# A change to a kernel

A Trainium2 kernel in raw Bass. Each change is traced through the code before it is run; then its result is given, and at the end why.

## The inputs

From the reference program:

~~~python
kernel_name = 'mk_xattn_ffn_d1_seqx_r4_8eb517'
~~~

The reference program's inputs, by name, type and shape:

~~~text
x: float32 [16, 256, 256]
ctx_1024: float32 [16, 256, 256]
L0_xattn_Wq1: float32 [256, 512]
L0_xattn_Wk1: float32 [256, 512]
L0_xattn_Wv1: float32 [256, 512]
L0_xattn_Wk2: float32 [256, 512]
L0_xattn_Wv2: float32 [256, 512]
L0_xattn_Wo: float32 [512, 256]
L0_xattn_bo: float32 [256]
L0_ffn_shared_w1: float32 [512, 256]
L0_ffn_shared_w2: float32 [256, 512]
L0_ffn_expert_w1: float32 [8, 512, 256]
L0_ffn_expert_w2: float32 [8, 256, 512]
L0_ffn_router_w: float32 [8, 256]
L0_ffn_ln_gamma: float32 [256]
L0_ffn_ln_beta: float32 [256]
~~~

## The kernel

This version passes the check below. Parts that the changes do not touch are left out, as marked.

~~~python
from contextlib import ExitStack
import concourse.bass as bass
from concourse import mybir
F32 = mybir.dt.float32
F16 = mybir.dt.float16
F32R = mybir.dt.float32r
I32 = mybir.dt.int32
U32 = mybir.dt.uint32
ALU = mybir.AluOpType
ACT = mybir.ActivationFunctionType
AX = mybir.AxisListType
P = 128
B, T, D = 16, 256, 256
HEADS, DH = 8, 64
INNER = HEADS * DH
KEYS = 2 * T
DC = D // P
IC = INNER // P
TB = T // P
KB = KEYS // P
UNITS = TB * HEADS
E, FW = 8, 512
FC = FW // P
EPS = 1e-5
QSCALE = DH ** -0.5
HSCALE = 16.0
RSCALE = 64.0
WSCALE = 64.0
TILES = B * TB
SLOTS = TILES + E - 1
RING = 8
OUTS = 4
ABSENT = 8192
FC_CTX, V2, FC_X, V3, Q0, Q1, K0, K1, K2, K3, V0, QUANT, V1 = range(13)
FRONT_AT = {0: FC_CTX, 2: V2, 3: FC_X, 5: V3, 6: Q0, 8: Q1, 9: K0, 10: K1, 11: K2, 12: K3, 13: V0, 14: QUANT, 15: V1}
FRONT = 13
SPLIT = 12
OT0, WO0, OT1, WO1, HT, UP0, UP1, DOWN = range(8)
TAIL_AT = {3: OT0, 4: WO0, 6: OT1, 7: WO1, 10: HT, 13: UP0, 14: UP1}
DOWN_AT = 2
TAIL = 8
HT_AT = next(u for u in TAIL_AT if TAIL_AT[u] == HT)
# ... lines 43 to 52 stand in the diff
def xattn_ffn(nc, x, ctx_in, wq1, wk1, wv1, wk2, wv2, wo, bo, sw1, sw2, ew1, ew2, router_w, gamma, beta, out):
    rows = nc.dram_tensor("rows", [B * T, 2 * D], F32, kind="Internal").ap()
    with ExitStack() as ctx:
        def sb(name, shape, dt):
            return ctx.enter_context(nc.sbuf_tensor(name, shape, dt))
        def bank(name):
            return ctx.enter_context(nc.psum_tensor(name, [P, 512], F32))
        def sem(name):
            return ctx.enter_context(nc.semaphore(name))
        ident = sb("ident", [P, P], F32)
# ... lines 63 to 66 left out
        minus_half = sb("minus_half", [P, TB], F32)
# ... lines 68 to 74 left out
        up_scale = sb("up_scale", [P, E + 1, FC], F32)
# ... lines 76 to 79 left out
        bo_row = sb("bo_row", [P, D], F32)
        rw_hi = sb("rw_hi", [P, DC, E], F16)
        rw_lo = sb("rw_lo", [P, DC, E], F16)
        x_in = sb("x_in", [P, TB, D], F32)
        c_in = sb("c_in", [P, TB, D], F32)
        x1 = sb("x1", [P, TB, D], F32)
        st1 = sb("st1", [P, TB, 6], F32)
        mv1 = sb("mv1", [P, TB, 2], F32)
        ve1 = sb("ve1", [P, TB], F32)
        rs1 = sb("rs1", [P, TB], F32)
        neg_mean1 = sb("neg_mean1", [P, TB], F32)
# ... lines 91 to 100 stand in the diff
        w_abs = sb("w_abs", [P, FC], F32)
# ... lines 102 to 111 stand in the diff
        ot_hi = sb("ot_hi", [P, IC, P], F16)
        ot_lo = sb("ot_lo", [P, IC, P], F16)
        xb = sb("xb", [P, TB, D], F32)
        x2 = sb("x2", [P, TB, D], F32)
        st2 = sb("st2", [P, TB, 6], F32)
        mv2 = sb("mv2", [P, TB, 2], F32)
        ve2 = sb("ve2", [P, TB], F32)
        rs2 = sb("rs2", [P, TB], F32)
        neg_mean2 = sb("neg_mean2", [P, TB], F32)
        shift2 = sb("shift2", [P, TB], F32)
        row = sb("row", [P, TB, 2 * D], F32)
        ht = sb("ht", [P, DC, T], F32)
        ht_hi = sb("ht_hi", [P, DC, T], F16)
        ht_lo = sb("ht_lo", [P, DC, T], F16)
        logits = sb("logits", [P, TILES, E], F32)
        th = sb("th", [P, 2, T], F32)
        gate = [sb(f"gate{i}", [P, 2, T], F32) for i in range(2)]
        g_hi = sb("g_hi", [P, FC, T], F16)
# ... lines 130 to 137 stand in the diff
        const_ready = sem("const_ready")
        weights_in = [sem(f"weights_in{i}") for i in range(6)]
# ... lines 140 to 145 left out
        prep_free = sem("prep_free")
        rw_hi_ready = sem("rw_hi_ready")
        diag_ready = sem("diag_ready")
        x_loaded = sem("x_loaded")
        c_loaded = sem("c_loaded")
        stats1 = sem("stats1")
        var1 = sem("var1")
        ve1_ready = sem("ve1_ready")
        rs1_ready = sem("rs1_ready")
        shift1_ready = sem("shift1_ready")
        x1_ready = sem("x1_ready")
# ... lines 157 to 164 stand in the diff
        scale_ready = sem("scale_ready")
        half_ready = sem("half_ready")
        half_up_ready = sem("half_up_ready")
        sign_ready = sem("sign_ready")
        tern_ready = sem("tern_ready")
        tern_moved = sem("tern_moved")
# ... lines 171 to 179 stand in the diff
        t_full = sem("t_full")
        route_full = sem("route_full")
# ... lines 182 to 185 left out
        xr_loaded = sem("xr_loaded")
        xb_ready = sem("xb_ready")
# ... lines 188 to 190 left out
        ve2_ready = sem("ve2_ready")
        rs2_ready = sem("rs2_ready")
        shift2_ready = sem("shift2_ready")
        hn_ready = sem("hn_ready")
        h_hi_ready = sem("h_hi_ready")
        h_lo_ready = sem("h_lo_ready")
        th_ready = sem("th_ready")
        gate_ready = sem("gate_ready")
        gated = sem("gated")
        g_hi_ready = sem("g_hi_ready")
        g_lo_ready = sem("g_lo_ready")
        shared_ready = sem("shared_ready")
        r_ready = sem("r_ready")
        rows_stored = sem("rows_stored")
# ... lines 205 to 232 left out
        def at_least(eng, s, value):
            if isinstance(value, int) and value <= 0:
                return
            eng.wait_ge(s, value)
# ... lines 237 to 251 left out
        def is_static(b):
            return isinstance(b, int)
        def has_front(b):
            return not is_static(b) or b + 1 < B
        def has_attention(b):
            return not is_static(b) or 0 <= b < B
        def has_tail(b):
            return not is_static(b) or 1 <= b <= B
        def has_down(b):
            return not is_static(b) or b >= 2
        def units_of(b):
            return range(UNITS)
        def matrix_of(f):
            return 1 if is_static(f) and f == 0 else f + 2
        def split_product(o, pairs):
            terms = [t for (lh, ll, rh, rl) in pairs for t in ((lh, rh), (lh, rl), (ll, rh))]
            for n, (l, r) in enumerate(terms):
                mm = nc.tensor.matmul(o, l, r, start=(n == 0), stop=(n == len(terms) - 1))
            return mm
        x_v = x.rearrange("b (t p) d -> b p t d", p=P)
        c_v = ctx_in.rearrange("b (t p) d -> b p t d", p=P)
        rows_v = rows.rearrange("(b t p) d -> b p t d", p=P, t=TB)
        ew1_v = ew1.rearrange("e (c p) d -> e p c d", p=P)
        ew2_v = ew2.rearrange("e (c p) f -> e p c f", p=P)
        raw_up = w_raw[:, :].rearrange("p (c d) -> p c d", c=FC)
        raw_down = w_raw[:, :].rearrange("p (c f) -> p c f", c=DC)
        fb2 = [a[:, :].rearrange("p (c t) -> p c t", c=2) for a in FB]
        fb_heads = [a[:, :].rearrange("p (h d) -> p h d", h=HEADS) for a in FB]
# ... lines 280 to 287 stand in the diff
            return ap.rearrange(form).bitcast(F32)
        map_columns = TILES * 2 * SLOTS
# ... lines 290 to 296 stand in the diff
            room[1] -= n
            return room[0][:, room[1]:room[1] + n]
        scale_terms = piece(SLOTS * FC * E).rearrange("p (c a e) -> p c a e", a=SLOTS, c=FC)
        score_e, hot, exps, incl, counts, place = (piece(TILES * E).rearrange("p (t e) -> p t e", e=E) for _ in range(6))
        steps32 = piece(E * TILES).rearrange("p (e t) -> p e t", e=E)
# ... lines 302 to 310 left out
        p_hi, p_lo = (piece(TILES // 2).bitcast(F16) for _ in range(2))
        iota_lane = x_in[:, 0, 0:P]
        iota_tile = x_in[:, 0, P:P + SLOTS]
        iota_tiles128 = x_in[:, 1, 0:TILES]
        iota_tile1 = x_in[:, 1, 32:32 + TILES]
# ... lines 316 to 329 stand in the diff
        g_rows = [g_ring[:, i, :] for i in range(RING)]
        iota_expert = iota_lane[:, 0:E]
        e_htf = [ht[:, :, 0:P], ht[:, :, P:2 * P]]
        e_hth = [ht_hi[:, :, 0:P], ht_hi[:, :, P:2 * P]]
        e_htl = [ht_lo[:, :, 0:P], ht_lo[:, :, P:2 * P]]
# ... lines 335 to 342 stand in the diff
        @block.sync
        def _(sp):
            sp.dma_start(c_in[:, :, :], c_v[0]).then_inc(c_loaded, 16)
            sp.dma_start(x_in[:, :, :], x_v[0]).then_inc(x_loaded, 16)
# ... lines 347 to 349 left out
            sp.dma_start(raw_up, sw1.rearrange("(c p) d -> p c d", p=P)).then_inc(raw_loaded, 16)
            sp.dma_start(landing[5].rearrange("p (c n) -> p c n", c=IC),
                         wo.rearrange("(c p) n -> p c n", p=P)).then_inc(weights_in[5], 16)
            sp.dma_start(rw_raw, router_w).then_inc(rw_in, 16)
            sp.dma_start(bo_raw, bo.rearrange("(a n) -> a n", a=1)).then_inc(bo_in, 16)
# ... lines 355 to 396 stand in the diff
            g = nc.gpsimd
            g.memset(ident[:, :], 0.0).then_inc(const_ready, 1)
# ... lines 399 to 402 left out
            g.memset(minus_half[:, :], -0.5).then_inc(const_ready, 1)
# ... lines 404 to 409 left out
            def number_lines():
                pool.wait_ge(x1_ready, B)
                g.iota(iota_lane, [[1, P]], base=0, channel_multiplier=0,
                       allow_small_or_imprecise_dtypes=True).then_inc(iota_ready, 1)
                g.iota(iota_tile, [[1, SLOTS]], base=0, channel_multiplier=0,
                       allow_small_or_imprecise_dtypes=True).then_inc(iota_ready, 1)
                g.iota(iota_tiles128, [[P, TILES]], base=0, channel_multiplier=0,
                       allow_small_or_imprecise_dtypes=True).then_inc(iota_ready, 1)
                g.iota(iota_tile1, [[1, TILES]], base=1, channel_multiplier=0,
                       allow_small_or_imprecise_dtypes=True).then_inc(iota_ready, 1)
                g.iota(iota_down, [[-1, E]], base=E, channel_multiplier=0,
                       allow_small_or_imprecise_dtypes=True).then_inc(iota_ready, 1)
                g.iota(iota_p, [[1, 1]], base=0, channel_multiplier=1,
                       allow_small_or_imprecise_dtypes=True).then_inc(iota_ready, 1)
# ... lines 424 to 474 stand in the diff
            pool.wait_ge(table_ready, 1)
            def gather(a):
                if a >= RING:
                    pool.wait_ge(e_out, a - RING + 1)
                g.indirect_dma_start(out=g_rows[a % RING], out_offset=None, in_=rows,
                                     in_offset=bass.IndirectOffsetOnAxis(ap=slot_idx[:, a:a + 1], axis=0),
                                     bounds_check=B * T - 1, oob_is_err=False).then_inc(gathered[a % RING], 16)
            for a in range(RING):
                gather(a)
            for a in range(SLOTS):
                pool.wait_ge(e_out, a + 1)
                g.indirect_dma_start(out=out, out_offset=bass.IndirectOffsetOnAxis(ap=slot_idx[:, a:a + 1], axis=0),
                                     in_=e_res[a % OUTS], in_offset=None,
                                     bounds_check=B * T - 1, oob_is_err=False).then_inc(stored[a % OUTS], 16)
                if a + RING < SLOTS:
                    gather(a + RING)
            for i in range(OUTS):
                pool.wait_ge(stored[i], 16 * len(range(i, SLOTS, OUTS)))
        @block.scalar
        def _(act):
            a_ = nc.scalar.activation
# ... lines 496 to 510 left out
            def prep_act(j):
                if j == SHARED_UP:
                    ternary_move((prep_full, j + 1), E, False, tb16, prep_free)
                elif j == ROUTER_W:
                    act.wait_ge(prep_full, j + 1)
                    tbr = TBK[:, 0:DC * E].rearrange("p (c e) -> p c e", c=DC)
                    a_(rw_hi[:, :, :], tbr, ACT.Copy, scale=RSCALE).then_inc(rw_hi_ready, 1)
                elif j == BIAS:
                    act.wait_ge(prep_full, j + 1)
                    a_(bo_row[:, :], TBK[:, 0:D], ACT.Copy).then_inc(prep_free, 1)
                elif j == SHARED_DOWN:
                    ternary_move((prep_full, j + 1), E, True, tb16, prep_free)
                else:
                    act.wait_ge(prep_full, j + 1)
                    a_(shared_row[:, :], TBK[:, 0:D], ACT.Copy).then_inc(prep_free, 1)
                    act.wait_ge(gb_in, 32)
                    act.wait_ge(half_up_ready, 1)
            def front_hi(b, par, e, j):
                f, fp = b + 1, 1 - par
                k = (j + fp) % 2
                if j == QUANT:
                    ternary_move((f_full, f * FRONT + QUANT + 1), e, fp == 1, fb16[k], tern_moved)
                    return
                act.wait_ge(f_full, f * FRONT + j + 1)
                if j in (FC_CTX, FC_X):
                    lo = T if j == FC_CTX else 0
                    a_(xt_hi[:, :, lo:lo + T], fb2[k], ACT.Copy).then_inc(f_hi, 1)
                elif j in (V0, V1, V2, V3):
# ... lines 539 to 553 stand in the diff
                last.then_inc(done, 1)
            def normalise_front(b):
                act.wait_ge(shift1_ready, b + 2)
                at_least(act, f_hi, (b + 1) * SPLIT)
                normalise([x1[:, 0, :], x1[:, 1, :]], x_in, rs1, shift1, x1_ready)
            def layernorm_tail(b):
                t = b - 1
                act.wait_ge(shift2_ready, t + 1)
                at_least(act, rows_stored, t * 16)
                normalise([row[:, 0, D:2 * D], row[:, 1, D:2 * D]], x2, rs2, shift2, hn_ready)
            def gate_hi(b, n):
                t = b - 1
                act.wait_ge(gated, t * 2 + n + 1)
                a_(g_hi[:, 2 * n:2 * n + 2, :], gate[n][:, :, :], ACT.Copy).then_inc(g_hi_ready, 1)
            def row_sums(n, down):
                cols, width = (DC, FW) if down else (FC, D)
                if is_static(n) and n < 3:
                    act.wait_ge(*((raw_by_pool, n * 16) if n else (raw_loaded, 16)))
                else:
                    act.wait_ge(raw_loaded, (n - 1) * 16)
# ... lines 574 to 578 left out
            def tail_act(b, j):
# ... lines 580 to 584 left out
                elif j == HT:
# ... lines 586 to 590 left out
                    a_(ht_hi[:, :, :], ht[:, :, :], ACT.Copy).then_inc(h_hi_ready, 1)
# ... lines 592 to 597 left out
            def body(b, par, e):
                for u in units_of(b):
                    g = b * UNITS + u
                    if is_static(b) and b == B and u == HT_AT + 3:
                        act.wait_ge(dve_step, 2)
                        a_(exps, exps, ACT.Exp, scale=1.0 / RSCALE).then_inc(exps_ready, 1)
# ... lines 604 to 611 left out
                    if is_static(b) and b == -1 and u < 6:
                        weight_hi(u)
# ... lines 614 to 630 stand in the diff
                        tail_act(b, TAIL_AT[u - 1])
                    if has_front(b) and u == SUMS_AT and not (is_static(b) and b <= 0):
                        row_sums(matrix_of(b + 1), par == 0)
                    if has_front(b) and u == NORM_X_AT:
# ... lines 635 to 675 left out
        def _(dve):
# ... lines 677 to 745 left out
            def stats_front(b):
                f = b + 1
                dve.wait_ge(x_loaded, (f + 1) * 16)
                for i in range(TB):
                    v.bn_stats(st1[:, i, :], x_in[:, i, :]).then_inc(stats1, 1)
            def variance_front(b):
# ... lines 752 to 756 left out
                v.tensor_scalar(ve1[:, :], mv1[:, :, 1], EPS, None, ALU.add).then_inc(ve1_ready, 1)
                v.tensor_scalar(neg_mean1[:, :], mv1[:, :, 0], -1.0, None, ALU.mult).then_inc(ve1_ready, 1)
            def front_lo(b, par, j):
                f, fp = b + 1, 1 - par
# ... lines 761 to 764 left out
                dve.wait_ge(f_hi, f * SPLIT + n + 1)
                if j in (FC_CTX, FC_X):
                    lo = T if j == FC_CTX else 0
                    v.tensor_tensor(xt_lo[:, :, lo:lo + T], fb2[k], xt_hi[:, :, lo:lo + T], ALU.subtract)\
                        .then_inc(f_lo, 1)
                elif j in (V0, V1, V2, V3):
                    jb = {V0: 0, V1: 1, V2: 2, V3: 3}[j]
                    v.scalar_tensor_tensor(v_st[fp][:, 1, jb, :, 0:DH], fb_heads[k], 1.0 / WSCALE,
# ... lines 773 to 784 stand in the diff
                v.reciprocal(inv_sum[:, :], sums[:, 4 * k:4 * k + 4]).then_inc(inv_ready, 1)
                dve.wait_ge(inv_ready, n + 1)
                dst = o_sb[:, k // 2, (k % 2) * 4 * DH:(k % 2 + 1) * 4 * DH].rearrange("p (h d) -> p h d", h=4)
                v.tensor_tensor(dst, o4[:, :, 0:DH], inv_sum[:, :].unsqueeze(2).broadcast_to([P, 4, DH]), ALU.mult)\
                    .then_inc(normed, 1)
# ... lines 790 to 794 left out
            def tail_dve(b, j):
                t = b - 1
                if j in (OT0, OT1):
                    dve.wait_ge(ot_hi_ready, t * 2 + (j == OT1) + 1)
                    v.tensor_tensor(ot_lo[:, :, :], TBK[:, :].rearrange("p (c t) -> p c t", c=IC),
                                    ot_hi[:, :, :], ALU.subtract).then_inc(ot_lo_ready, 1)
                elif j in (WO0, WO1):
                    i = int(j == WO1)
                    dve.wait_ge(t_full, t * TAIL + j + 1)
                    if i == 0:
                        dve.wait_ge(xb_ready, t + 1)
# ... lines 806 to 912 left out
            def body(b, par, e):
                for u in units_of(b):
# ... lines 915 to 919 left out
                    if is_static(b) and b == B and u == 14:
                        count_tokens()
                    if is_static(b) and b == B + 1 and u == 1:
# ... lines 923 to 930 stand in the diff
                        tail_dve(b - 1, DOWN)
                    if has_front(b) and u - 1 in FRONT_AT:
# ... lines 933 to 946 stand in the diff
                        if u == 1:
                            variance_front(b)
# ... lines 949 to 959 left out
            def split_lo(a, s):
                dve.wait_ge(e_ht_hi, a + 1)
                v.tensor_tensor(e_htl[s], e_htf[s], e_hth[s], ALU.subtract).then_inc(e_ht_lo, 1)
            def gate_up(a, s):
                dve.wait_ge(e_up_full, a + 1)
                sc = tile_scale[:, bass.ds(a, 1), :].rearrange("p a c -> p (a c)")
                v.tensor_tensor(e_up[s].rearrange("p (c t) -> p c t", c=FC),
                                PT[s][:, :].rearrange("p (c t) -> p c t", c=FC),
                                spread(sc, [P, FC, P], 2), ALU.mult).then_inc(e_u, 1)
# ... lines 969 to 1003 left out
        def _(pe):
# ... lines 1005 to 1029 left out
            def front_job(b, par, j):
# ... lines 1031 to 1041 left out
                if j in (FC_CTX, FC_X):
                    if j == FC_X:
                        pe.wait_ge(x1_ready, f + 1)
                    src = c_in if j == FC_CTX else x1
# ... lines 1046 to 1049 left out
                elif j in (V0, V1, V2, V3):
                    jb = {V0: 0, V1: 1, V2: 2, V3: 3}[j]
# ... lines 1052 to 1062 left out
                else:
                    cols = slice((j - K0) * P, (j - K0 + 1) * P)
                    for n, w in enumerate((WK1, WK2)):
                        last = split_product(fb2[k][:, n, :], [(w_hi[:, w, c, cols], w_lo[:, w, c, cols],
# ... lines 1067 to 1103 stand in the diff
                mm(S[0][:, 0:TILES * E], below16[:, :], hot16, start=True, stop=True)
                mm(S[1][:, 0:TILES * E], ones16[:, :], hot16, start=True, stop=True).then_inc(ranks_ready, 1)
            def route(src):
                for i in range(TB):
                    tok = slice(i * P, (i + 1) * P)
# ... lines 1109 to 1112 left out
            def tail_job(b, j):
# ... lines 1114 to 1119 left out
                if j in (OT0, OT1):
                    i = int(j == OT1)
                    pe.wait_ge(normed, t * 4 + 2 * i + 2)
# ... lines 1123 to 1141 left out
                elif j in (UP0, UP1):
                    if j == UP0:
                        pe.wait_ge(h_lo_ready, t + 1)
# ... lines 1145 to 1150 left out
                else:
                    pe.wait_ge(g_lo_ready, t * 2 + 2)
                    for i in range(TB):
                        tok = slice(i * P, (i + 1) * P)
                        for c in range(FC):
# ... lines 1156 to 1180 stand in the diff
                        tail_job(b - 1, DOWN)
                    if is_static(b) and b == B and u == HT_AT + 1:
                        pe.wait_ge(h_lo_ready, B)
                        route(FB[0]).then_inc(route_full, 1)
                    if is_static(b) and b == B and u == 13:
                        ranks()
                    if is_static(b) and b <= 0 and u in PREP_AT[b]:
# ... lines 1188 to 1195 stand in the diff
                for i in range(TILES):
                    last = mm(TBK[:, n * 2 * SLOTS:(n + 1) * 2 * SLOTS].rearrange("p (g a) -> p g a", g=2),
                              lane_hot[:, i, :], m[:, i, :, :], start=(i == 0), stop=(i == TILES - 1))
# ... lines 1199 to 1258 left out
~~~

## The check

Each version is built for the chip and then run in the instruction-level simulator with its race detector on. The run must end, and the outputs must be finite and agree with the reference within bounds. A version can fail by a data race, a semaphore race, a deadlock, NaN or inf, wrong values, a read of memory that it has not written, or a refusal by the build. The simulator fills memory that was never written with NaN and refuses most reads of bytes that still belong to an earlier tile.

## Change 1, to the kernel above

~~~diff
--- before.py
+++ after.py
@@ -43,10 +43,15 @@
 LATE = (99,)
 NORM_X_AT = 2
 NORM_H_AT = 9
-GATE_HI_AT = {14: 0}
+GATE_HI_AT = {15: 0}
 SUMS_AT = 1
 QUANTISE_AT = {4: 0, 7: 1, 10: 2}
 SHARED_Q = 2
+NU = B * UNITS
+LAG = 4
+PT_RING = 6
+PROBS_RING = 3
+HL_RING = 4
 ROUTER_W, BIAS, SHARED_UP, SHARED_DOWN, SHARED_ROW = range(5)
 PREP_AT = {-1: {6: ROUTER_W, 7: BIAS, 8: SHARED_UP}, 0: {4: SHARED_DOWN, 6: SHARED_ROW}}
 PREP = 5
@@ -91,10 +96,8 @@
         shift1 = sb("shift1", [P, TB], F32)
         xt_hi = sb("xt_hi", [P, DC, KEYS], F16)
         xt_lo = sb("xt_lo", [P, DC, KEYS], F16)
-        q_stage = [sb(f"q_stage{i}", [P, 2, 2, T], F16) for i in range(2)]
-        k_stage = [sb(f"k_stage{i}", [P, 2, KEYS], F16) for i in range(3)]
-        q_st = [sb(f"q_st{i}", [P, HEADS, 2, T], F16) for i in range(2)]
-        k_st = [sb(f"k_st{i}", [P, HEADS, KEYS], F16) for i in range(2)]
+        q_st = sb("q_st", [P, 2, 2, IC, T], F16)
+        k_st = [sb(f"k_st{i}", [P, 2, IC, KEYS], F16) for i in range(2)]
         v_st = [sb(f"v_st{i}", [P, 2, KB, HEADS, DH], F16) for i in range(2)]
         pause = sb("pause", [P, 1], F32)
         w_raw = sb("w_raw", [P, 1024], F32)
@@ -102,10 +105,10 @@
         w_half = sb("w_half", [P, 2, FC], F32)
         above = sb("above", [P, 1024], F16)
         under = sb("under", [P, 1024], F16)
-        probs = [sb(f"probs{i}", [P, KEYS], F32) for i in range(2)]
+        probs = [sb(f"probs{i}", [P, KEYS], F32) for i in range(PROBS_RING)]
         neg_max = sb("neg_max", [P, 4], F32)
-        pt_hi = [sb(f"pt_hi{i}", [P, KB, P], F16) for i in range(2)]
-        pt_lo = [sb(f"pt_lo{i}", [P, KB, P], F16) for i in range(2)]
+        p_split = [sb(f"p_split{i}", [P, 2, KEYS], F16) for i in range(HL_RING)]
+        pt = sb("pt", [P, PT_RING, 2 * KB, P], F16)
         sums = sb("sums", [P, UNITS], F32)
         inv_sum = sb("inv_sum", [P, 4], F32)
         o_sb = sb("o_sb", [P, TB, INNER], F32)
@@ -130,8 +133,8 @@
         g_lo = sb("g_lo", [P, FC, T], F16)
         rw_raw = gate[0][0:E, 0, :]
         bo_raw = gate[1][0:1, 0, :]
-        S = [bank("S0"), bank("S1")]
-        PT = [bank("PT0"), bank("PT1")]
+        S = [bank(f"S{i}") for i in range(4)]
+        PT = S[2:4]
         O = bank("O")
         FB = [bank("FB0"), bank("FB1")]
         TBK = bank("TBK")
@@ -157,8 +160,6 @@
         f_full = sem("f_full")
         f_hi = sem("f_hi")
         f_lo = sem("f_lo")
-        q_stacked = [sem("q_stacked0"), sem("q_stacked1")]
-        k_stacked = [sem(f"k_stacked{i}") for i in range(IC)]
         raw_loaded = sem("raw_loaded")
         raw_by_pool = sem("raw_by_pool")
         abs_ready = sem("abs_ready")
@@ -171,9 +172,9 @@
         scores_ready = sem("scores_ready")
         max_ready = sem("max_ready")
         probs_ready = sem("probs_ready")
-        pt_ready = sem("pt_ready")
-        pt_hi_ready = sem("pt_hi_ready")
-        pt_lo_ready = sem("pt_lo_ready")
+        p_hi_ready = sem("p_hi_ready")
+        p_lo_ready = sem("p_lo_ready")
+        pt_in = [sem(f"pt_in{i}") for i in range(PT_RING)]
         pv_done = sem("pv_done")
         inv_ready = sem("inv_ready")
         normed = sem("normed")
@@ -280,8 +281,8 @@
         fb16 = [a[:, :].bitcast(F16) for a in FB]
         tb16 = TBK[:, :].bitcast(F16)
         tb2 = TBK[:, :].rearrange("p (c t) -> p c t", c=2)
-        landing = [k_st[0][:, 0:4, :], k_st[0][:, 4:8, :], k_st[1][:, 0:4, :], k_st[1][:, 4:8, :],
-                   q_st[1][:, 0:4, :, :].rearrange("p h a t -> p h (a t)"), q_st[1][:, 4:8, :, :].rearrange("p h a t -> p h (a t)")]
+        landing = [k_st[0][:, 0, :, :], k_st[0][:, 1, :, :], k_st[1][:, 0, :, :], k_st[1][:, 1, :, :],
+                   v_st[1][:, 0, :, :, :].rearrange("p k h d -> p k (h d)"), v_st[1][:, 1, :, :, :].rearrange("p k h d -> p k (h d)")]
         landing = [a.rearrange("p a b -> p (a b)").bitcast(F32) for a in landing]
         diag = row[:, 0, 0:2 * P].rearrange("p (c t) -> p c t", c=DC)
         def as_floats(ap, form):
@@ -290,7 +291,7 @@
         spare = [as_floats(v_st[1][:, :, :, :, :], "p a b h t -> p (a b h t)"),
                  as_floats(v_st[0][:, :, :, :, :], "p a b h t -> p (a b h t)")[:, map_columns // 2:],
                  above[:, :].bitcast(F32), under[:, :].bitcast(F32)]
-        spare += [as_floats(a[:, :, :, :], "p c k t -> p (c k t)") for a in q_stage]
+        spare += [as_floats(a[:, :, :], "p a k -> p (a k)") for a in p_split[0:2]]
         spare = [[a, a.shape[1]] for a in spare]
         def piece(n):
             room = next(a for a in spare if a[1] >= n)
@@ -316,14 +317,14 @@
         iota_down = x_in[:, 1, 64:64 + E]
         iota_p = x_in[:, 1, 96:97]
         ones32 = x_in[:, 1, 128:128 + TILES]
-        lane_hot = q_st[0][:, :, :, :].rearrange("p a h t -> p (a h t)").rearrange("p (t l) -> p t l", l=P)
+        lane_hot = pt[:, 0:4, :, :].rearrange("p r k t -> p (r k) t")
         tile_hot = w_raw[:, :].bitcast(F16)[:, 0:TILES * SLOTS].rearrange("p (t a) -> p t a", a=SLOTS)
-        map_ids = q_st[1][:, :, :, :].rearrange("p a h t -> p (a h t)")[:, 0:TILES * 2 * SLOTS]\
+        map_ids = q_st[:, :, :, :, :].rearrange("p i a c t -> p (i a c t)")[:, 0:TILES * 2 * SLOTS]\
             .rearrange("p (t g a) -> p t g a", g=2, a=SLOTS)
         map_probs = v_st[0][:, :, :, :, :].rearrange("p a b h t -> p (a b h t)")[:, 0:TILES * 2 * SLOTS]\
             .rearrange("p (t g a) -> p t g a", g=2, a=SLOTS)
-        diag_all = k_st[1][:, :, :].rearrange("p a b -> p (a b)").bitcast(F32)
-        row_scales = k_st[0][:, :, :].rearrange("p a b -> p (a b)").bitcast(F32)\
+        diag_all = k_st[1][:, :, :, :].rearrange("p a b c -> p (a b c)").bitcast(F32)
+        row_scales = k_st[0][:, :, :, :].rearrange("p a b c -> p (a b c)").bitcast(F32)\
             .rearrange("p (e d) -> p e d", e=E)
         g_ring = w_split[:, :, :, :, :].rearrange("p a n c m -> p (a n c m)").bitcast(F32)[:, 0:RING * 2 * D]\
             .rearrange("p (r d) -> p r d", r=RING)
@@ -335,8 +336,8 @@
         e_up = [x1[:, 0:2, :].rearrange("p a b -> p (a b)"), x2[:, 0:2, :].rearrange("p a b -> p (a b)")]
         e_tanh = [xb[:, :, :].rearrange("p a b -> p (a b)"), c_in[:, :, :].rearrange("p a b -> p (a b)")]
         e_gate = [o_sb[:, 0, :], o_sb[:, 1, :]]
-        e_gh = [k_stage[0][:, 0, :], k_stage[0][:, 1, :]]
-        e_gl = [k_stage[1][:, 0, :], k_stage[1][:, 1, :]]
+        e_gh = [pt[:, 4, 0:4, :].rearrange("p k t -> p (k t)"), pt[:, 4, 4:8, :].rearrange("p k t -> p (k t)")]
+        e_gl = [pt[:, 5, 0:4, :].rearrange("p k t -> p (k t)"), pt[:, 5, 4:8, :].rearrange("p k t -> p (k t)")]
         e_yv = [w_raw[:, 0:D], w_raw[:, D:2 * D]]
         OE = [O[:, 0:D], FB[1][:, 0:D]]
         e_res = [row[:, i // 2, (i % 2) * D:(i % 2 + 1) * D] for i in range(OUTS)]
@@ -355,42 +356,39 @@
             sp.dma_start(gb[:, 0, :], gamma.rearrange("(c p) -> p c", p=P), allow_slow_non_contiguous=True).then_inc(gb_in, 16)
             sp.dma_start(gb[:, 1, :], beta.rearrange("(c p) -> p c", p=P), allow_slow_non_contiguous=True).then_inc(gb_in, 16)
             sp.dma_start(xb[:, :, :], x_v[0]).then_inc(xr_loaded, 16)
+            def raw_load(f):
+                sp.wait_ge(tern_ready, f + SHARED_Q)
+                e, down = f // 2, f % 2 == 1
+                sp.dma_start(raw_down if down else raw_up, (ew2_v if down else ew1_v)[e]).then_inc(raw_loaded, 16)
+            def turn_probs(g):
+                sp.wait_ge(p_lo_ready, g + 1)
+                if g >= PT_RING:
+                    sp.wait_ge(pv_done, g - PT_RING + 1)
+                sp.dma_start(pt[:, g % PT_RING, :, :], p_split[g % HL_RING][:, :, :].rearrange("p a k -> p (a k)"),
+                             transpose=True).then_inc(pt_in[g % PT_RING], 16)
             def body(b, par, e):
                 f, t, fp = b + 1, b - 1, 1 - par
-                if has_front(b) and not (is_static(b) and b == -1):
-                    at_least(sp, tern_ready, f + SHARED_Q)
-                    src = (ew1_v if fp == 0 else ew2_v)[bass.ds(e, 1)].rearrange("e p c d -> p (e c) d")
-                    sp.dma_start(raw_up if fp == 0 else raw_down, src).then_inc(raw_loaded, 16)
-                if has_front(b):
-                    if not is_static(b) or f + 1 < B:
-                        nb = bass.ds(f + 1, 1)
-                        sp.wait_ge(f_full, f * FRONT + FC_CTX + 1)
-                        sp.dma_start(c_in[:, :, :], c_v[nb].rearrange("b p t d -> p (b t) d")).then_inc(c_loaded, 16)
-                        sp.wait_ge(x1_ready, f + 1)
-                        sp.dma_start(x_in[:, :, :], x_v[nb].rearrange("b p t d -> p (b t) d")).then_inc(x_loaded, 16)
-                if has_down(b):
-                    sp.wait_ge(r_ready, b - 1)
-                    sp.dma_start(rows_v[bass.ds(b - 2, 1)].rearrange("b p t d -> p (b t) d"), row[:, :, :])\
-                        .then_inc(rows_stored, 16)
-                if has_front(b):
-                    for s in range(2):
-                        sp.wait_ge(f_lo, f * SPLIT + Q0 + s + 1)
-                        for odd in range(2):
-                            for half in range(2):
-                                sp.dma_start(q_st[fp][half * DH:(half + 1) * DH, 4 * s + odd:4 * s + odd + 3:2, :, :],
-                                             q_stage[s][odd * DH:(odd + 1) * DH, :, :, :]).then_inc(q_stacked[s], 16)
-                    for c in range(IC):
-                        sp.wait_ge(f_lo, f * SPLIT + K0 + c + 1)
-                        for odd in range(2):
-                            for half in range(2):
-                                sp.dma_start(k_st[fp][half * DH:(half + 1) * DH, 2 * c + odd, :],
-                                             k_stage[c % 3][odd * DH:(odd + 1) * DH, half, :])\
-                                    .then_inc(k_stacked[c], 16)
-                if has_tail(b):
-                    if not is_static(b) or t + 1 < B:
+                for u in units_of(b):
+                    g = b * UNITS + u
+                    if b == 0 and u == 4:
+                        raw_load(1)
+                    if u == 13 and 2 <= b + 2 < B:
+                        raw_load(b + 2)
+                    if has_front(b) and f + 1 < B:
+                        if u == 2:
+                            sp.wait_ge(f_full, f * FRONT + FC_CTX + 1)
+                            sp.dma_start(c_in[:, :, :], c_v[f + 1]).then_inc(c_loaded, 16)
+                        if u == 4:
+                            sp.wait_ge(x1_ready, f + 1)
+                            sp.dma_start(x_in[:, :, :], x_v[f + 1]).then_inc(x_loaded, 16)
+                    if has_down(b) and u == 5:
+                        sp.wait_ge(r_ready, b - 1)
+                        sp.dma_start(rows_v[b - 2], row[:, :, :]).then_inc(rows_stored, 16)
+                    if has_tail(b) and t + 1 < B and u == 9:
                         sp.wait_ge(x2_ready, t * 2 + 2)
-                        sp.dma_start(xb[:, :, :], x_v[bass.ds(t + 1, 1)].rearrange("b p t d -> p (b t) d"))\
-                            .then_inc(xr_loaded, 16)
+                        sp.dma_start(xb[:, :, :], x_v[t + 1]).then_inc(xr_loaded, 16)
+                    if 0 <= g - 1 < NU:
+                        turn_probs(g - 1)
             slots(sp, body)
         @block.gpsimd
         def _(pool):
@@ -424,51 +422,65 @@
                 g.memset(ones32, 1.0).then_inc(iota_ready, 1)
                 pool.wait_ge(f_lo, B * SPLIT)
                 g.memset(g_ring, 0.0).then_inc(zeroed, 1)
+            def ternary(n):
+                pool.wait_ge(sign_ready, n * 2 + 2)
+                g.tensor_tensor(above[:, :], above[:, :], under[:, :], ALU.subtract).then_inc(tern_ready, 1)
+            def split_probs(n):
+                pool.wait_ge(p_hi_ready, n + 1)
+                g.tensor_tensor(p_split[n % HL_RING][:, 1, :], probs[n % PROBS_RING][:, :], p_split[n % HL_RING][:, 0, :],
+                                ALU.subtract).then_inc(p_lo_ready, 1)
+            def gate_scale(t, j):
+                pool.wait_ge(gate_ready, t * 2 + j + 1)
+                sc = up_scale[:, E, 2 * j:2 * j + 2].unsqueeze(2).broadcast_to([P, 2, T])
+                g.tensor_tensor(gate[j][:, :, :], gate[j][:, :, :], sc, ALU.mult).then_inc(gated, 1)
+            def gate_rest(t, j):
+                pool.wait_ge(g_hi_ready, t * 2 + j + 1)
+                g.tensor_tensor(g_lo[:, 2 * j:2 * j + 2, :], gate[j][:, :, :], g_hi[:, 2 * j:2 * j + 2, :],
+                                ALU.subtract).then_inc(g_lo_ready, 1)
             def body(b, par, e):
                 f, t, fp = b + 1, b - 1, 1 - par
-                if has_front(b):
-                    pool.wait_ge(ve1_ready, f * 2 + 2)
-                    g.tensor_tensor(rs1[:, :], ve1[:, :], minus_half[:, :], ALU.pow).then_inc(rs1_ready, 1)
-                    pool.wait_ge(rs1_ready, f + 1)
-                    g.tensor_tensor(shift1[:, :], neg_mean1[:, :], rs1[:, :], ALU.mult).then_inc(shift1_ready, 1)
-                def ternary():
-                    n = matrix_of(f)
-                    pool.wait_ge(sign_ready, n * 2 + 2)
-                    g.tensor_tensor(above[:, :], above[:, :], under[:, :], ALU.subtract).then_inc(tern_ready, 1)
-                if is_static(b) and b == -1:
-                    pool.wait_ge(tern_ready, 1)
-                    g.dma_start(out=raw_up, in_=ew1_v[0]).then_inc(raw_by_pool, 16)
-                if has_front(b) and not has_tail(b):
-                    ternary()
-                if is_static(b) and b == -1:
-                    pool.wait_ge(tern_ready, 2)
-                    g.dma_start(out=raw_down, in_=sw2.rearrange("(c p) f -> p c f", p=P)).then_inc(raw_by_pool, 16)
-                if has_down(b):
-                    pool.wait_ge(shared_ready, b - 1)
-                    g.tensor_tensor(row[:, :, 0:D], row[:, :, 0:D], x2[:, :, :], ALU.add).then_inc(r_ready, 1)
-                if is_static(b) and b == B:
-                    number_lines()
-                if has_tail(b):
-                    pool.wait_ge(xr_loaded, (t + 1) * 16)
-                    if is_static(b) and b == 1:
-                        pool.wait_ge(prep_free, PREP)
-                    g.tensor_tensor(xb[:, :, :], xb[:, :, :], bo_row[:, :].unsqueeze(1).broadcast_to([P, TB, D]),
-                                    ALU.add).then_inc(xb_ready, 1)
-                    pool.wait_ge(ve2_ready, t * 2 + 2)
-                    g.tensor_tensor(rs2[:, :], ve2[:, :], minus_half[:, :], ALU.pow).then_inc(rs2_ready, 1)
-                    pool.wait_ge(rs2_ready, t + 1)
-                    g.tensor_tensor(shift2[:, :], neg_mean2[:, :], rs2[:, :], ALU.mult).then_inc(shift2_ready, 1)
-                    pool.wait_ge(h_hi_ready, t + 1)
-                    g.tensor_tensor(ht_lo[:, :, :], ht[:, :, :], ht_hi[:, :, :], ALU.subtract).then_inc(h_lo_ready, 1)
-                    if has_front(b):
-                        ternary()
-                    for j in range(2):
-                        pool.wait_ge(gate_ready, t * 2 + j + 1)
-                        sc = up_scale[:, E, 2 * j:2 * j + 2].unsqueeze(2).broadcast_to([P, 2, T])
-                        g.tensor_tensor(gate[j][:, :, :], gate[j][:, :, :], sc, ALU.mult).then_inc(gated, 1)
-                        pool.wait_ge(g_hi_ready, t * 2 + j + 1)
-                        g.tensor_tensor(g_lo[:, 2 * j:2 * j + 2, :], gate[j][:, :, :], g_hi[:, 2 * j:2 * j + 2, :],
-                                        ALU.subtract).then_inc(g_lo_ready, 1)
+                for u in units_of(b):
+                    n = b * UNITS + u
+                    if has_down(b) and u < 2:
+                        gate_rest(b - 2, u)
+                    if has_front(b) and u == 2:
+                        pool.wait_ge(ve1_ready, f * 2 + 2)
+                        g.tensor_tensor(rs1[:, :], ve1[:, :], minus_half[:, :], ALU.pow).then_inc(rs1_ready, 1)
+                        pool.wait_ge(rs1_ready, f + 1)
+                        g.tensor_tensor(shift1[:, :], neg_mean1[:, :], rs1[:, :], ALU.mult).then_inc(shift1_ready, 1)
+                    if b == -1 and u == 3:
+                        pool.wait_ge(tern_ready, 1)
+                        g.dma_start(out=raw_up, in_=ew1_v[0]).then_inc(raw_by_pool, 16)
+                        ternary(1)
+                        pool.wait_ge(tern_ready, 2)
+                        g.dma_start(out=raw_down, in_=sw2.rearrange("(c p) f -> p c f", p=P)).then_inc(raw_by_pool, 16)
+                    if has_tail(b) and u == 3:
+                        pool.wait_ge(xr_loaded, (t + 1) * 16)
+                        if b == 1:
+                            pool.wait_ge(prep_free, PREP)
+                        g.tensor_tensor(xb[:, :, :], xb[:, :, :], bo_row[:, :].unsqueeze(1).broadcast_to([P, TB, D]),
+                                        ALU.add).then_inc(xb_ready, 1)
+                    if has_down(b) and u == 4:
+                        pool.wait_ge(shared_ready, b - 1)
+                        g.tensor_tensor(row[:, :, 0:D], row[:, :, 0:D], x2[:, :, :], ALU.add).then_inc(r_ready, 1)
+                    if b == B and u == 5:
+                        number_lines()
+                    if has_tail(b) and u == 9:
+                        pool.wait_ge(ve2_ready, t * 2 + 2)
+                        g.tensor_tensor(rs2[:, :], ve2[:, :], minus_half[:, :], ALU.pow).then_inc(rs2_ready, 1)
+                        pool.wait_ge(rs2_ready, t + 1)
+                        g.tensor_tensor(shift2[:, :], neg_mean2[:, :], rs2[:, :], ALU.mult).then_inc(shift2_ready, 1)
+                    if has_front(b) and b >= 1 and u == 11:
+                        ternary(matrix_of(f))
+                    if has_tail(b) and u == 12:
+                        pool.wait_ge(h_hi_ready, t + 1)
+                        g.tensor_tensor(ht_lo[:, :, :], ht[:, :, :], ht_hi[:, :, :], ALU.subtract).then_inc(h_lo_ready, 1)
+                    if b == 0 and u == 13:
+                        ternary(matrix_of(f))
+                    if has_tail(b) and u >= 14:
+                        gate_scale(t, u - 14)
+                    if 0 <= n - 1 < NU:
+                        split_probs(n - 1)
             slots(pool, body)
             pool.wait_ge(rows_stored, 16 * B)
             pool.wait_ge(zeroed, 1)
@@ -539,15 +551,10 @@
                     jb = {V0: 0, V1: 1, V2: 2, V3: 3}[j]
                     a_(v_st[fp][:, 0, jb, :, 0:DH], fb_heads[k], ACT.Copy, scale=1.0 / WSCALE).then_inc(f_hi, 1)
                 elif j in (Q0, Q1):
-                    at_least(act, q_stacked[j - Q0], f * 64)
-                    a_(q_stage[j - Q0][:, :, 0, :], fb2[k], ACT.Copy, scale=1.0 / WSCALE).then_inc(f_hi, 1)
+                    s = 2 * (j - Q0)
+                    a_(q_st[:, fp, 0, s:s + 2, :], fb2[k], ACT.Copy, scale=1.0 / WSCALE).then_inc(f_hi, 1)
                 else:
-                    c = j - K0
-                    if c == 3:
-                        act.wait_ge(k_stacked[0], f * 64 + 64)
-                    else:
-                        at_least(act, k_stacked[3 if c == 0 else c], f * 64)
-                    a_(k_stage[c % 3][:, 0, :], FB[k][:, :], ACT.Copy, scale=1.0 / WSCALE).then_inc(f_hi, 1)
+                    a_(k_st[fp][:, 0, j - K0, :], FB[k][:, :], ACT.Copy, scale=1.0 / WSCALE).then_inc(f_hi, 1)
             def normalise(dst, src, rs, shift, done):
                 for i in range(TB):
                     last = a_(dst[i], src[:, i, :], ACT.Identity, bias=shift[:, i:i + 1], scale=rs[:, i:i + 1])
@@ -614,17 +621,11 @@
                     if is_static(b) and b <= 0:
                         for n in {(-1, 5): (0,), (-1, 10): (1,), (0, 1): (2,), (0, 6): (3,)}.get((b, u), ()):
                             row_sums(n, n > 1)
-                    if (has_attention(b) and not (is_static(b) and b == 0 and u == 0)) or (is_static(b) and b == B and u == 0):
-                        act.wait_ge(pt_ready, g)
-                        if not (is_static(b) and b == 0 and u < 3):
-                            act.wait_ge(pv_done, g - 2)
-                        a_(pt_hi[(u + 1) % 2][:, :, :], PT[(u + 1) % 2][:, :].rearrange("p (k i) -> p k i", k=KB),
-                           ACT.Copy).then_inc(pt_hi_ready, 1)
                     if has_attention(b):
                         act.wait_ge(max_ready, g + 1)
-                        if not (is_static(b) and b == 0 and u < 2):
-                            act.wait_ge(pt_ready, g - 1)
-                        a_(probs[u % 2][:, :], S[u % 2][:, :], ACT.Exp, bias=neg_max[:, u % 4:u % 4 + 1],
+                        if g >= PROBS_RING:
+                            act.wait_ge(p_lo_ready, g - PROBS_RING + 1)
+                        a_(probs[g % PROBS_RING][:, :], S[u % 4][:, :], ACT.Exp, bias=neg_max[:, u % 4:u % 4 + 1],
                            accum_out=sums[:, u:u + 1])\
                             .then_inc(probs_ready, 1)
                     if has_tail(b) and TAIL_AT.get(u - 1) in LATE:
@@ -773,12 +774,18 @@
                                            v_st[fp][:, 0, jb, :, 0:DH], ALU.mult, ALU.subtract).then_inc(f_lo, 1)
                 elif j in (Q0, Q1):
                     s = j - Q0
-                    v.scalar_tensor_tensor(q_stage[s][:, :, 1, :], fb2[k], 1.0 / WSCALE, q_stage[s][:, :, 0, :],
+                    v.scalar_tensor_tensor(q_st[:, fp, 1, 2 * s:2 * s + 2, :], fb2[k], 1.0 / WSCALE,
+                                           q_st[:, fp, 0, 2 * s:2 * s + 2, :], ALU.mult, ALU.subtract).then_inc(f_lo, 1)
+                else:
+                    c = j - K0
+                    v.scalar_tensor_tensor(k_st[fp][:, 1, c, :], FB[k][:, :], 1.0 / WSCALE, k_st[fp][:, 0, c, :],
                                            ALU.mult, ALU.subtract).then_inc(f_lo, 1)
-                else:
-                    s = (j - K0) % 3
-                    v.scalar_tensor_tensor(k_stage[s][:, 1, :], FB[k][:, :], 1.0 / WSCALE, k_stage[s][:, 0, :],
-                                           ALU.mult, ALU.subtract).then_inc(f_lo, 1)
+            def round_probs(g):
+                dve.wait_ge(probs_ready, g + 1)
+                if g >= HL_RING:
+                    old = g - HL_RING
+                    dve.wait_ge(pt_in[old % PT_RING], 16 * (old // PT_RING + 1))
+                v.tensor_copy(p_split[g % HL_RING][:, 0, :], probs[g % PROBS_RING][:, :]).then_inc(p_hi_ready, 1)
             def normalise_heads(n, k):
                 o4 = O[:, (k % 2) * 4 * DH:(k % 2 + 1) * 4 * DH].rearrange("p (h d) -> p h d", h=4)
                 dve.wait_ge(pv_done, (n + 1) * 4)
@@ -923,8 +930,10 @@
                         place_tokens()
                     if has_attention(b):
                         dve.wait_ge(scores_ready, g + 1)
-                        v.tensor_reduce(neg_max[:, u % 4:u % 4 + 1], S[u % 2][:, :], AX.X, ALU.max, negate=True)\
+                        v.tensor_reduce(neg_max[:, u % 4:u % 4 + 1], S[u % 4][:, :], AX.X, ALU.max, negate=True)\
                             .then_inc(max_ready, 1)
+                    if 0 <= g - 1 < NU:
+                        round_probs(g - 1)
                     if has_tail(b) and TAIL_AT.get(u - 1, LATE[0]) not in LATE:
                         tail_dve(b, TAIL_AT[u - 1])
                     if has_down(b) and u == DOWN_AT + 1:
@@ -933,14 +942,9 @@
                         front_lo(b, par, FRONT_AT[u - 1])
                     if has_attention(b) and u == 0:
                         front_lo(b - 1, 1 - par, V1)
-                    if (has_attention(b) and not (is_static(b) and b == 0 and u == 0)) or (is_static(b) and b == B and u == 0):
-                        s = (u + 1) % 2
-                        dve.wait_ge(pt_hi_ready, g)
-                        v.tensor_tensor(pt_lo[s][:, :, :], PT[s][:, :].rearrange("p (k i) -> p k i", k=KB),
-                                        pt_hi[s][:, :, :], ALU.subtract).then_inc(pt_lo_ready, 1)
-                    if u % 4 == 1 and ((has_attention(b) and not (is_static(b) and b == 0 and u == 1)) or
-                                       (is_static(b) and b == B and u == 1)):
-                        normalise_heads(b * 4 + u // 4 - 1, (u // 4 - 1) % 4)
+                    group = b * 4 + u // 4 - 2
+                    if u % 4 == 0 and 0 <= group < 4 * B:
+                        normalise_heads(group, group % 4)
                     if has_front(b):
                         if u == 0:
                             stats_front(b)
@@ -1067,37 +1071,34 @@
                                                                 xt_hi[:, c, n * T:(n + 1) * T], xt_lo[:, c, n * T:(n + 1) * T])
                                                             for c in range(DC)])
                 last.then_inc(f_full, 1)
-            def scores(b, par, u):
-                g = b * UNITS + u
-                ib, h = u // HEADS, u % HEADS
+            def scores(g):
+                b, u = g // UNITS, g % UNITS
+                par, c, ib = b % 2, (u // 2) % IC, u // HEADS
+                if ib == 0:
+                    pe.wait_ge(f_lo, b * SPLIT + K0 + c + 1)
+                if g >= 4:
+                    pe.wait_ge(probs_ready, g - 2)
+                tok = slice(ib * P, (ib + 1) * P)
+                for n, (ql, kl) in enumerate(((0, 0), (0, 1), (1, 0))):
+                    for odd in range(2):
+                        rows_ = slice(odd * DH, (odd + 1) * DH)
+                        last = mm(S[(u + odd) % 4][:, :], q_st[rows_, par, ql, c, tok], k_st[par][rows_, kl, c, :],
+                                  start=(n == 0), stop=(n == 2))
+                        if n == 2:
+                            last.then_inc(scores_ready, 1)
+            def weigh_values(g):
+                u, par = g % UNITS, (g // UNITS) % 2
+                h, r = u % HEADS, g % PT_RING
                 if u == 0:
-                    for s in range(2):
-                        pe.wait_ge(q_stacked[s], (b + 1) * 64)
-                    for c in range(IC):
-                        pe.wait_ge(k_stacked[c], (b + 1) * 64)
-                if not (is_static(b) and b == 0 and u < 2):
-                    pe.wait_ge(probs_ready, g - 1)
-                for k in range(2):
-                    last = mm(S[u % 2][:, :], q_st[par][:, h, k, ib * P:(ib + 1) * P], k_st[par][:, h, :],
-                              start=(k == 0), stop=(k == 1))
-                last.then_inc(scores_ready, 1)
-            def transpose_probs(g, s, ring):
-                pe.wait_ge(probs_ready, g + 1)
-                if ring:
-                    pe.wait_ge(pt_lo_ready, g - 1)
-                for k in range(KB):
-                    last = nc.tensor.transpose(PT[s][:, k * P:(k + 1) * P], probs[s][:, k * P:(k + 1) * P], ident[:, :])
-                last.then_inc(pt_ready, 1)
-            def weigh_values(g, u, par, group, ring):
-                h = u % HEADS
-                if u % 4 == 0 and ring:
-                    pe.wait_ge(normed, group)
-                pe.wait_ge(pt_lo_ready, g + 1)
+                    pe.wait_ge(f_lo, (g // UNITS + 1) * SPLIT)
+                if u % 4 == 0 and g >= 8:
+                    pe.wait_ge(normed, g // 4 - 1)
+                pe.wait_ge(pt_in[r], 16 * (g // PT_RING + 1))
                 o1 = O[:, h * DH:(h + 1) * DH]
                 for jb in range(KB):
-                    mm(o1, pt_hi[u % 2][:, jb, :], v_st[par][:, 0, jb, h, :], start=(jb == 0), stop=False)
-                    mm(o1, pt_hi[u % 2][:, jb, :], v_st[par][:, 1, jb, h, :], start=False, stop=False)
-                    last = mm(o1, pt_lo[u % 2][:, jb, :], v_st[par][:, 0, jb, h, :], start=False, stop=(jb == KB - 1))
+                    mm(o1, pt[:, r, jb, :], v_st[par][:, 0, jb, h, :], start=(jb == 0), stop=False)
+                    mm(o1, pt[:, r, jb, :], v_st[par][:, 1, jb, h, :], start=False, stop=False)
+                    last = mm(o1, pt[:, r, KB + jb, :], v_st[par][:, 0, jb, h, :], start=False, stop=(jb == KB - 1))
                 last.then_inc(pv_done, 1)
             def ranks():
                 pe.wait_ge(onehot_ready, 1)
@@ -1156,25 +1157,13 @@
                             mm(tb2[:, i, :], g_hi[:, c, tok], down16[:, E, c, :], start=(c == 0), stop=False)
                             last = mm(tb2[:, i, :], g_lo[:, c, tok], down16[:, E, c, :], start=False, stop=(c == FC - 1))
                 last.then_inc(t_full, 1)
-            def values(b, par, u):
-                last = is_static(b) and b == B
-                if (has_attention(b) and not (is_static(b) and b == 0 and u < 2)) or (last and u < 2):
-                    g, pu = b * UNITS + u, (u - 2) % UNITS
-                    pp = par if u >= 2 else 1 - par
-                    weigh_values(g - 2, pu, pp, b * 4 + (u - 2) // 4, not (is_static(b) and g - 2 < 4))
             def body(b, par, e):
-                last_slot = is_static(b) and b == B
                 for u in units_of(b):
                     g = b * UNITS + u
-                    if (has_attention(b) and not (is_static(b) and b == 0 and u == 0)) or (last_slot and u == 0):
-                        transpose_probs(g - 1, (u + 1) % 2, not (is_static(b) and g - 1 < 2))
-                    late = u % 4 == 2
-                    if not late:
-                        values(b, par, u)
-                    if u + 1 < UNITS and has_attention(b):
-                        scores(b, par, u + 1)
-                    elif u + 1 == UNITS and (not is_static(b) or b + 1 < B):
-                        scores(b + 1, 1 - par, 0)
+                    if u % 2 == 0 and 0 <= g + 2 < NU:
+                        scores(g + 2)
+                    if 0 <= g - LAG < NU:
+                        weigh_values(g - LAG)
                     if has_tail(b) and u in TAIL_AT:
                         tail_job(b, TAIL_AT[u])
                     if has_down(b) and u == DOWN_AT:
@@ -1188,8 +1177,6 @@
                         prep_job(PREP_AT[b][u])
                     if has_front(b) and u in FRONT_AT:
                         front_job(b, par, FRONT_AT[u])
-                    if late:
-                        values(b, par, u)
             slots(pe, body)
             pe.wait_ge(maps_ready, 4)
             for n, m in enumerate((map_ids, map_probs)):
~~~

### Trace

1. The diff in order.
- Constants: GATE_HI_AT moves to 15; NU, LAG=4, PT_RING=6, PROBS_RING=3, HL_RING=4 appear.
- SBUF: q_stage, k_stage and the stacked q_st/k_st give way to one q_st and two k_st. probs goes to 3 buffers; p_split (4) and pt (6 slots) replace pt_hi/pt_lo.
- PSUM: S has four banks, PT = S[2:4].
- Semaphores: q_stacked, k_stacked, pt_ready, pt_hi_ready and pt_lo_ready go; p_hi_ready, p_lo_ready and pt_in[6] come.
- Aliases: landing, spare, lane_hot, map_ids, diag_all, row_scales, e_gh, e_gl.
- SP: body per unit, DMA transposes in `turn_probs`.
- Pool: body per unit, `split_probs`.
- ACT: front_hi writes q_st/k_st directly, the PT copy is removed, the Exp wait changes.
- DVE: front_lo targets, `round_probs`, later `normalise_heads`.
- PE: paired `scores`, `weigh_values` from pt with LAG 4, PE transposes removed.

2. Space, per partition. Removed: q_stage 4 KiB, k_stage 6, q_st 16, k_st 16, pt_hi/pt_lo 4, which is 46. Added: q_st 2·2·4·256·2 B = 8 KiB, k_st 16, one probs 2, p_split 8, pt 6·8·128·2 B = 12, which is 46. The sum is unchanged. PSUM: 4 S + O + 2 FB + TBK = 8 banks, which fits.

3. Alias sizes. lane_hot needs 32·128 = 4096 fp16, and pt[:, 0:4] has 4·8·128 = 4096. map_ids needs 32·2·39 = 2496, and q_st has 4096. Landing 4 and 5 are 4·8·64 = 2048 fp16, the old size. The p_split spares are 512 floats each, as q_stage was. These close.

4. Is the DMA transpose legal? It is 2-byte, 128 partitions, SBUF destination, issued from SP. The Trainium skill's DMA page allows this on HWDGE and warns only about two transposing streams; all of these come from SP. Source columns are hi 0..511 and lo 512..1023, so slots 0..3 hold hi and KB+jb holds lo, as `weigh_values` reads.

5. The probability rings. Exp(g) waits p_lo_ready ≥ g-2, so unit g-3, the last user of probs[g%3], is split. At g=3 that is value 1, at g=20 it is 18. `round_probs(g)` waits pt_in for g-4: for g=4 pt_in[0] ≥ 16, for g=10 (old 6) pt_in[0] ≥ 32. `turn_probs(g)` waits pv_done ≥ g-5, so unit g-6 has released slot g%6. That also means pt_in[r] was consumed at its earlier value, so two DMAs on one pt_in never overlap. These close.

6. `scores(g)`, even g. It writes S[g%4] and S[(g+1)%4]. Old users are g-4 and g-3, and probs_ready ≥ g-2 covers both. Head 2c+odd matches the 64-row half. The two row tiles use different banks. For g=0, called at b=-1, u=14, the wait is f_lo ≥ 7, from K0 at u=9/10. The last call is g=254 at b=15, u=12. No cycle shows. q_st and k_st of parity fp were last read by batch b-1, whose last scores were issued at slot b-1, u=12. The f_full wait of slot b follows them on PE, whose matmuls complete in program order. Closed.

7. `weigh_values` and the O bank. O is a single bank of 512 fp32, and heads 0..3 and 4..7 use its two column halves. The old wait for group G was `pe.wait_ge(normed, group)` with group = G: every earlier group was read out before any write of G. The new one is `if u % 4 == 0 and g >= 8: pe.wait_ge(normed, g // 4 - 1)`, so only groups through G-2 are read out.

8. Do PE and DVE then touch O together? At b=0, u=8, DVE runs `normalise_heads(0, 0)`: it waits pv_done ≥ 4 and reads O[:, 0:256]. At b=0, u=8, PE runs weigh_values(4): g=4 skips the normed wait, waits pt_in[4] ≥ 16, then writes O[:, 256:320]. pv_done=4 is raised by unit 3 just before. DVE's read needs only that; PE's next writes need only unit 4's transpose. Does pt_in[4] imply the read? Its chain is probs(4), round_probs(4) on DVE at u=5, p_lo and the DMA, all before normalise_heads at DVE u=8. So nothing orders the O read against the writes of units 4..7. The next O wait is at g=8 (normed ≥ 1), after units 4..7 have been issued. The columns are disjoint, but the bank and all four quadrants are the same. The Trainium skill's PSUM page says that a TensorE write and a VectorE read in the same bank and quadrant collide even at disjoint columns. In the middle, G=8 waits normed ≥ 7 while group 7 may still be being read. The fault recurs for every group.

9. v_st under LAG 4. Unit 15 of batch b-1 is weighed at slot b, u=3. FRONT_AT still places V2 at u=2. At b=1, PE issues unit 14 and then front job V2 at u=2, with f_full = 2·13+2. ACT's front_hi waits only `f_full` and writes v_st[0][:, 0, 2]. PE then runs weigh_values(15) at u=3, reading v_st[0][:, 0, 2, 7]. Does another ACT wait close it? The pv_done wait went out with the PT copy. Exp waits max_ready and p_lo_ready; neither follows unit 15's matmuls. Some of the ACT body is left out, but the printed V branch carries no wait beyond f_full. DVE's V2 lo write looks the same. With the old lag of 2, unit 15 was issued at u=1, before V2. So here a second overwrite is unordered with the read, on real bytes.

10. Pool and SP order. At b=0, u=13, `ternary(3)` precedes SP's raw_load(2), which waits tern_ready 4. raw_loaded then reaches 48, which row_sums(4) asks for. gate_rest at u=0,1 precedes DOWN on PE at u=2. OT1 at u=6 waits normed t·4+4, reached at DVE u=4. No deadlock appears in the printed lines.

11. Weighing. Build and space close, and no wait cycle was found. The first fault met is in slot b=0: PE writes to O for units 4..7 unordered with DVE's read of group 0 in the same bank. The second, at b=1, is ACT's V2 write into v_st[0] against unit 15's matmuls. Neither has an ordering edge in the printed code. The forecast is a data race, by bank conflict on O or by v_st. Wrong values would be only a consequence.

Verdict before the run: it fails with a data race (chance of passing: 4 in 100).

### Result

The version failed with a data race.

~~~text
PsumBankConflict: PSUM bank conflict (core 0): DVE READ(O) and the earlier PE WRITE(O) both use PSUM bank 4, partitions 0-31, and nothing orders them: the earlier instruction is PE instruction #260 and engine DVE is only synchronized with PE instructions through #242.
Prior Instruction I-8701 :  PE Matmult out=[dt.float32@O_set+256:[[512, 128], [1, 64]]] in=[dt.float16@v_st0_set+1792:[[4096, 128], [1, 64]], dt.float16@pt_set+4992:[[6144, 128], [1, 128]]] start_tensor_calc=False stop_tensor_calc=True tile_size=(128, 128) tile_position=(0, 0)  update:S[pv_done]++1
Current Instruction I-4570 : DVE TensorTensor wait:S[inv_ready]>=1 out=[dt.float32@o_sb_set:[[1024, 128], [1, 256]]] in=[dt.float32@O_set:[[512, 128], [1, 256]], dt.float32@inv_sum_set:[[4, 128], [1, 4], [0, 64]]] op=AluOpType.mult  update:S[normed]++1
~~~

## Trying a fix

Step 8 found this: PE #260 is unit 4's last matmul (`O_set+256`, pt slot 4); I-4570, group 0's multiply, reads bank 4. `weigh_values` needs `normed` ≥ `g // 4`, from `g` = 4. Step 9's V2 needs `pv_done`; WO0's `x2` write needs `r_ready`, Pool's order being swapped.

~~~diff
--- before.py
+++ after.py
@@ -550,4 +550,6 @@
                 elif j in (V0, V1, V2, V3):
                     jb = {V0: 0, V1: 1, V2: 2, V3: 3}[j]
+                    if j == V2:
+                        at_least(act, pv_done, b * UNITS)
                     a_(v_st[fp][:, 0, jb, :, 0:DH], fb_heads[k], ACT.Copy, scale=1.0 / WSCALE).then_inc(f_hi, 1)
                 elif j in (Q0, Q1):
@@ -811,4 +813,5 @@
                     if i == 0:
                         dve.wait_ge(xb_ready, t + 1)
+                        at_least(dve, r_ready, t)
                         at_least(dve, r_ready, t)
                     v.scalar_tensor_tensor(x2[:, i, :], TBK[:, 0:D], 1.0 / WSCALE, xb[:, i, :], ALU.mult, ALU.add)\
@@ -1092,6 +1095,6 @@
                 if u == 0:
                     pe.wait_ge(f_lo, (g // UNITS + 1) * SPLIT)
-                if u % 4 == 0 and g >= 8:
-                    pe.wait_ge(normed, g // 4 - 1)
+                if u % 4 == 0 and g >= 4:
+                    pe.wait_ge(normed, g // 4)
                 pe.wait_ge(pt_in[r], 16 * (g // PT_RING + 1))
                 o1 = O[:, h * DH:(h + 1) * DH]
~~~

Group G now starts after `normed` = G. DVE reads group G-1 at slot 4G+4, where PE starts group G, and that DVE step needs only earlier PE slots, so no cycle appears. ACT's V2 waits for unit 15 at u=3, and DVE's low half follows through `f_hi`. Pool's sum into `row` at u=4 now precedes DVE's `x2` write at u=5. No space changes. Edges lost in left-out lines remain the main risk. Chance of passing: 72 in 100.

The patched version passed the check.

The pass bears out that the `normed` wait closes the reported fault, with no deadlock in the simulator; the patched version was not run on a chip. It cures the fault and gives up PE's writing of group G while DVE reads G-1, which one bank does not allow. The V2 hunk was not run alone. The `r_ready` hunk changes no order: the second `at_least(dve, r_ready, t)` in it is context, so the wait already stood in the left-out lines and the added one repeats it. Pool's sum into `row` already preceded DVE's `x2` write, so the word "now" in the try is wrong there.

## Why change 1 failed

The deciding rule is on the Trainium skill's PSUM page: a TensorE write and a VectorE read in one bank and quadrant collide at disjoint columns too. Before the change `pe.wait_ge(normed, group)`, from group 1 on, kept them apart. A chip is exposed: if they overlap, it raises `PSUM_COLLISION`, status 1004, and the read mostly returns wrong data.

The trace in hindsight. The forecast was right, and steps 7 and 8 decided it. Three remarks slip. In step 8 "So nothing orders the O read against the writes of units 4..7" holds for units 4 and 5 only: before unit 6, in slot u=10, PE issues `scores(12)`, which waits for `probs_ready` ≥ 10. That takes unit 9's Exp and so unit 9's maximum, which DVE computes in slot u=9, after group 0's multiply. Step 11 repeats the range. In step 8 "The fault recurs for every group" is also too wide: there are 64 groups, and nothing is weighed after group 63, so 63 of the reads are exposed. In step 4 the DMA page does not warn "only" about two transposing streams: it also warns of a transpose beside remote writes between cores, which the printed code does not show.

Step 9's `v_st` overwrite is not in the message and was not run alone. Its missing order follows from printed lines, with part of the ACT body left out; the patched version supplies it with a wait on `pv_done` before V2, which is 16 at b=1.

Step 10 passes over Pool's swap: the sum into `row`, which reads `x2`, used to precede the `xb` sum and now follows it. That was harmless, since the context of the fix shows that DVE already waited for `r_ready` before WO0's write. Step 10's count of `tern_ready` leans on increments for matrices 0 and 2 in left-out lines. The patched version's pass supports steps 2 to 6 in the simulator only.

To carry over. When a change moves or loosens the wait that frees a PSUM bank between PE and the engine that drains it, recompute that wait for the first group and a middle one, and count by bank and quadrant, since two column halves of one bank are no double buffer.
